# A change to a kernel

A Trainium2 kernel in raw Bass. Each change is traced through the code before it is run; then its result is given, and at the end why.

## The inputs

From the reference program:

~~~python
kernel_name = 'mk_dlrm_tower_d1_rec_r8_974bc6'
~~~

The reference program's inputs, by name, type and shape:

~~~text
dense_ctx: float32 [1024, 16]
ids: int32 [1024, 32]
tbl_0: float32 [125000, 64]
tbl_1: float32 [1000, 64]
tbl_2: float32 [1250, 64]
tbl_3: float32 [1000, 64]
tbl_4: float32 [1250, 64]
tbl_5: float32 [12500, 64]
tbl_6: float32 [1250, 64]
tbl_7: float32 [12500, 64]
tbl_8: float32 [1250, 64]
tbl_9: float32 [1000, 64]
tbl_10: float32 [1000, 64]
tbl_11: float32 [1000, 64]
tbl_12: float32 [1250, 64]
tbl_13: float32 [1250, 64]
tbl_14: float32 [125000, 64]
tbl_15: float32 [125000, 64]
tbl_16: float32 [12500, 64]
tbl_17: float32 [1000, 64]
tbl_18: float32 [12500, 64]
tbl_19: float32 [1000, 64]
tbl_20: float32 [1000, 64]
tbl_21: float32 [1000, 64]
tbl_22: float32 [1000, 64]
tbl_23: float32 [12500, 64]
tbl_24: float32 [12500, 64]
tbl_25: float32 [12500, 64]
tbl_26: float32 [1250, 64]
tbl_27: float32 [1250, 64]
tbl_28: float32 [1000, 64]
tbl_29: float32 [1250, 64]
tbl_30: float32 [1000, 64]
tbl_31: float32 [1250, 64]
W_top1: float32 [544, 512]
b_top1: float32 [512]
W_top2: float32 [512, 256]
b_top2: float32 [256]
W_top3: float32 [256, 1]
L0_rec_kernels: float32 [496, 64, 64]
~~~

## The kernel

This version passes the check below.

~~~python
from contextlib import ExitStack
import concourse.bass as bass
from concourse import mybir
SAMPLES, FEATURES, DIM = 1024, 32, 64
PAIRS = FEATURES * (FEATURES - 1) // 2
DENSE = 16
HIN, H1, H2 = FEATURES + PAIRS + DENSE, 512, 256
ROWS = 128
TILES = SAMPLES // ROWS
GF = 4
GROUPS = FEATURES // GF
GCOLS = GF * DIM
BANK = 512
BANK_PAIRS = BANK // DIM
UNIT_PAIRS = 16
UNIT_COLS = UNIT_PAIRS * DIM
Y_SLOTS = 3
T_SLOTS = 3
XT_SLOTS = 4
XT_AHEAD = 3
BLOCKS = 2
CHUNK_PAIRS = 16
CHUNK_COLS = CHUNK_PAIRS * DIM
CHUNKS = PAIRS // CHUNK_PAIRS
K_SLOTS = 3
KB = -(-HIN // 128)
KLAST = HIN - (KB - 1) * 128
ACT_SHARE = 0.33
EXTRAS = 5
def first_pair(i):
    return i * (FEATURES - 1) - i * (i - 1) // 2
def plan_units():
    steps = []
    for r in range(GROUPS):
        g = GROUPS - 1 - r
        rows = [i for i in range(GF * g + GF - 1, GF * g - 1, -1) if i < FEATURES - 1]
        units, small = [], []
        def close():
            if small:
                p0 = first_pair(small[-1])
                units.append((p0, sum(FEATURES - 1 - i for i in small),
                              [(i, i + 1, FEATURES - 1 - i, first_pair(i) - p0) for i in reversed(small)]))
                small.clear()
        for i in rows:
            n = FEATURES - 1 - i
            if sum(FEATURES - 1 - k for k in small) + n > UNIT_PAIRS:
                close()
            if n <= UNIT_PAIRS:
                small.append(i)
            else:
                half = (n + 1) // 2
                units.append((first_pair(i), half, [(i, i + 1, half, 0)]))
                units.append((first_pair(i) + half, n - half, [(i, i + 1 + half, n - half, 0)]))
        close()
        steps.append(units)
    return steps
STEPS = plan_units()
UNITS = [(r, unit) for r, step in enumerate(STEPS) for unit in step]
UPT = len(UNITS)
assert UPT % Y_SLOTS == 0 and UPT % T_SLOTS == 0
FIRST_UNIT = [sum(len(s) for s in STEPS[:r]) for r in range(GROUPS)]
ACT_PAIRS = [round(unit[1] * ACT_SHARE) for _, unit in UNITS]
ACT_SUMS = [sum(1 for a in ACT_PAIRS[:u + 1] if a) for u in range(UPT)]
APT = ACT_SUMS[-1]
CHUNK_OF = [(PAIRS - 1 - unit[0]) // CHUNK_PAIRS for _, unit in UNITS]
def tower_kernel(nc, dense_ctx, ids, tables, W1, b1, W2, b2, W3, K, out):
    f32, f32r, i32 = mybir.dt.float32, mybir.dt.float32r, mybir.dt.int32
    ALU = mybir.AluOpType
    ACT = mybir.ActivationFunctionType
    X_AXIS = mybir.AxisListType.X
    ids_v = ids.rearrange("(t p) f -> t p f", p=ROWS)
    dense_v = dense_ctx.rearrange("(t p) c -> t p c", p=ROWS)
    out_v = out.rearrange("(m k p) o -> m p (k o)", k=2, p=ROWS)
    ctx = ExitStack()
    with ctx:
        def sb(name, shape, dt):
            return ctx.enter_context(nc.sbuf_tensor(name, shape, dt))
        def ps(name, cols):
            return ctx.enter_context(nc.psum_tensor(name, [128, cols], f32))
        def sem(name):
            return ctx.enter_context(nc.semaphore(name))
        k_split = sb("k_split", [128, PAIRS * DIM], f32r)
        x = sb("x", [128, 2, FEATURES * DIM], f32)
        x_hi = sb("x_hi", [128, BLOCKS, GF, 2, DIM], f32r)
        x_lo = sb("x_lo", [128, BLOCKS, GF, 2, DIM], f32r)
        xt_hi = sb("xt_hi", [128, XT_SLOTS, GF, ROWS], f32r)
        xt_lo = sb("xt_lo", [128, XT_SLOTS, GF, ROWS], f32r)
        prod = sb("prod", [128, T_SLOTS, UNIT_COLS], f32)
        h_in = sb("h_in", [128, 2, HIN], f32)
        scratch = sb("scratch", [128, K_SLOTS * CHUNK_COLS], f32)
        hin_t = scratch[:, 0:KB * 256].rearrange("p (k b) -> p k b", k=KB)
        h1_t = scratch[:, KB * 256:KB * 256 + 4 * 256].rearrange("p (k b) -> p k b", k=4)
        h2_t = scratch[:, KB * 256 + 4 * 256:KB * 256 + 6 * 256].rearrange("p (k b) -> p k b", k=2)
        w1 = sb("w1", [128, KB, H1], f32)
        w2 = sb("w2", [128, H1 // 128, H2], f32)
        w3 = sb("w3", [128, H2 // 128], f32)
        bias1 = sb("bias1", [128, H1 // 128], f32)
        bias2 = sb("bias2", [128, H2 // 128], f32)
        ids_sb = sb("ids_sb", [128, 2, FEATURES], i32)
        ident = sb("ident", [128, 128], f32)
        ident_r = sb("ident_r", [128, 128], f32r)
        y_out = sb("y_out", [128, 2], f32)
        y = [ps(f"y{n}", UNIT_COLS) for n in range(Y_SLOTS)]
        aux_a, aux_b = ps("aux_a", BANK), ps("aux_b", BANK)
        ident_made = sem("ident_made")
        ident_ready = sem("ident_ready")
        k_in = [sem(f"k_in{n}") for n in range(K_SLOTS)]
        k_hi_done = sem("k_hi_done")
        k_ready = sem("k_ready")
        weights_in = sem("weights_in")
        ids_in = [sem(f"ids_in{n}") for n in range(2)]
        gathered = [[sem(f"gathered{k}_{r}") for r in range(GROUPS)] for k in range(2)]
        x_hi_done = sem("x_hi_done")
        x_lo_done = sem("x_lo_done")
        xt_filled = sem("xt_filled")
        xt_ready = sem("xt_ready")
        y_ready = sem("y_ready")
        prod_done = sem("prod_done")
        dve_summed = sem("dve_summed")
        act_summed = sem("act_summed")
        z_done = sem("z_done")
        dense_in = [sem(f"dense_in{n}") for n in range(2)]
        mlp_filled = sem("mlp_filled")
        mlp_drained = sem("mlp_drained")
        out_done = sem("out_done")
        block = ctx.enter_context(nc.Block())
        def wait(eng, semaphore, value):
            if not isinstance(value, int) or value > 0:
                eng.wait_ge(semaphore, value)
        def turned_of(m, half):
            return m * EXTRAS + 1 + half
        def layer(m, n):
            return m * EXTRAS + 2 + n
        def twice(cols):
            return cols.rearrange("b (f k d) -> b f k d", f=GF, k=1).to_broadcast([128, GF, 2, DIM])
        def pairs_of_tiles(eng, body):
            body(0, True, False)
            with eng.Fori(1, TILES // 2 - 1) as m:
                body(m, False, False)
            body(TILES // 2 - 1, False, True)
        @block.sync
        def _(sp):
            for c in range(CHUNKS):
                if c >= K_SLOTS:
                    sp.wait_ge(k_ready, c - K_SLOTS + 1)
                p0 = PAIRS - (c + 1) * CHUNK_PAIRS
                src = K[p0:p0 + CHUNK_PAIRS].rearrange("p d e -> d p e")
                s = c % K_SLOTS
                for lane in (0, DIM):
                    dst = scratch[lane:lane + DIM, s * CHUNK_COLS:(s + 1) * CHUNK_COLS]
                    sp.dma_start(dst.rearrange("d (p e) -> d p e", e=DIM), src).then_inc(k_in[s], 16)
            full = (KB - 1) * 128
            sp.dma_start(w1[:, 0:KB - 1, :], W1[0:full].rearrange("(k p) n -> p k n", p=128)).then_inc(weights_in, 16)
            sp.dma_start(w1[0:KLAST, KB - 1, :], W1[full:HIN]).then_inc(weights_in, 16)
            sp.dma_start(w2[:, :, :], W2.rearrange("(k p) n -> p k n", p=128)).then_inc(weights_in, 16)
            sp.dma_start(w3[:, :], W3.rearrange("(k p) o -> p (k o)", p=128), allow_slow_non_contiguous=True).then_inc(weights_in, 16)
            sp.dma_start(bias1[:, :], b1.rearrange("(k p) -> p k", p=128), allow_slow_non_contiguous=True).then_inc(weights_in, 16)
            sp.dma_start(bias2[:, :], b2.rearrange("(k p) -> p k", p=128), allow_slow_non_contiguous=True).then_inc(weights_in, 16)
            def body(m, first, last):
                for k in range(2):
                    if not first:
                        sp.wait_ge(mlp_filled, turned_of(m - 1, k))
                    sp.dma_start(h_in[:, k, FEATURES + PAIRS:HIN], dense_v[2 * m + k]).then_inc(dense_in[k], 16)
                if not first:
                    store(m - 1)
            def store(m):
                sp.wait_ge(mlp_drained, layer(m, 3))
                sp.dma_start(out_v[m], y_out[:, :], allow_slow_non_contiguous=True).then_inc(out_done, 16)
            pairs_of_tiles(sp, body)
            store(TILES // 2 - 1)
            sp.wait_ge(out_done, 16 * (TILES // 2))
        @block.gpsimd
        def _(pool):
            nc.gpsimd.memset(ident[:, :], 0.0).then_inc(ident_made, 1)
            pool.wait_ge(ident_made, 1)
            nc.gpsimd.affine_select(out=ident[:, :], in_=ident[:, :], compare_op=ALU.not_equal, fill=1.0,
                                    base=0, pattern=[[-1, 128]], channel_multiplier=1).then_inc(ident_made, 1)
            def load_ids(t, k):
                pool.dma_start(ids_sb[:, k, :], ids_v[t]).then_inc(ids_in[k], 16)
            def gather(k, r):
                g = GROUPS - 1 - r
                for f in range(GF * g, GF * g + GF):
                    nc.gpsimd.indirect_dma_start(
                        x[:, k, f * DIM:(f + 1) * DIM], None, tables[f],
                        bass.IndirectOffsetOnAxis(ap=ids_sb[:, k, f:f + 1], axis=0)).then_inc(gathered[k][r], 16)
            def low_part(m, k, r):
                q = (2 * m + k) * GROUPS + r
                g = GROUPS - 1 - r
                wait(pool, gathered[k][r], (m + 1) * 16 * GF)
                wait(pool, x_hi_done, q + 1)
                wait(pool, xt_filled, q + 1 - BLOCKS)
                nc.gpsimd.tensor_tensor(x_lo[:, r % BLOCKS], twice(x[:, k, g * GCOLS:(g + 1) * GCOLS]),
                                        x_hi[:, r % BLOCKS].bitcast(f32), ALU.subtract).then_inc(x_lo_done, 1)
            def next_tile(m, k, m2, k2, more):
                if more:
                    load_ids(2 * m + k + 2, k)
                wait(pool, ids_in[k2], (m2 + 1) * 16)
                before = 2 * m2 + k2 - 1
                wait(pool, prod_done, (before) * UPT)
                wait(pool, z_done, before)
                pool.nop(nofuse=True)
                for r in range(GROUPS // 2):
                    gather(k2, r)
                low_part(m2, k2, 0)
                gather(k2, 4)
                low_part(m2, k2, 1)
                gather(k2, 5)
                low_part(m2, k2, 2)
                gather(k2, 6)
                gather(k2, 7)
                low_part(m2, k2, 3)
                for r in range(4, GROUPS):
                    low_part(m2, k2, r)
            load_ids(0, 0)
            load_ids(1, 1)
            pool.wait_ge(ids_in[0], 16)
            for r in range(GROUPS + 1):
                if r < GROUPS:
                    gather(0, r)
                if r:
                    low_part(0, 0, r - 1)
            def body(m, first, last):
                next_tile(m, 0, m, 1, not last)
                if not last:
                    next_tile(m, 1, m + 1, 0, True)
            pairs_of_tiles(pool, body)
        @block.tensor
        def _(pe):
            def transpose_x(m, k, r, behind_mlp):
                q = (2 * m + k) * GROUPS + r
                wait(pe, x_lo_done, q + 1)
                wait(pe, xt_ready, q)
                if behind_mlp is not None:
                    pe.wait_ge(mlp_drained, behind_mlp)
                for part, bank in ((x_hi, aux_a), (x_lo, aux_b)):
                    for f in range(GF):
                        rows = part[:, r % BLOCKS, f].rearrange("b k d -> b (k d)")
                        last = nc.tensor.matmul(bank[:, f * ROWS:(f + 1) * ROWS], rows, ident_r[:, :],
                                                start=True, stop=True)
                last.then_inc(xt_filled, 1)
            def units(m, k, r, first):
                t = 2 * m + k
                q = t * GROUPS + r
                wait(pe, xt_ready, q + 1)
                for n, (p0, pairs, segments) in enumerate(STEPS[r]):
                    u = FIRST_UNIT[r] + n
                    if first and k == 0:
                        pe.wait_ge(k_ready, CHUNK_OF[u] + 1)
                    wait(pe, prod_done, t * UPT + u + 1 - Y_SLOTS)
                    dst = y[u % Y_SLOTS]
                    for i, _, count, place in segments:
                        cuts = [place] + [c for c in (BANK_PAIRS,) if place < c < place + count] + [place + count]
                        for part in (xt_hi, xt_lo):
                            for a, b in zip(cuts, cuts[1:]):
                                last = nc.tensor.matmul(
                                    dst[:, a * DIM:b * DIM], part[:, r % XT_SLOTS, i % GF, :],
                                    k_split[:, (p0 + a) * DIM:(p0 + b) * DIM],
                                    start=part is xt_hi, stop=part is xt_lo)
                    last.then_inc(y_ready, 1)
            def transpose_h(m, k):
                t = 2 * m + k
                wait(pe, dve_summed, (t + 1) * UPT)
                wait(pe, act_summed, (t + 1) * APT)
                wait(pe, z_done, t + 1)
                wait(pe, dense_in[k], (m + 1) * 16)
                for b in range(KB - 1):
                    nc.tensor.transpose(aux_a[:, b * ROWS:(b + 1) * ROWS], h_in[:, k, b * 128:(b + 1) * 128], ident[:, :])
                nc.tensor.transpose(aux_b[0:KLAST, 0:ROWS], h_in[:, k, (KB - 1) * 128:HIN], ident[:, :])\
                    .then_inc(mlp_filled, 1)
            def layer1(m):
                pe.wait_ge(mlp_drained, turned_of(m, 1))
                for n in range(H1 // 128):
                    dst = (aux_a, aux_b)[n // 2][:, n % 2 * 256:n % 2 * 256 + 256]
                    for b in range(KB):
                        rows = 128 if b < KB - 1 else KLAST
                        last = nc.tensor.matmul(dst, w1[0:rows, b, n * 128:(n + 1) * 128], hin_t[0:rows, b, :],
                                                start=b == 0, stop=b == KB - 1)
                last.then_inc(mlp_filled, 1)
            def layer2(m):
                pe.wait_ge(mlp_drained, layer(m, 1))
                for n in range(H2 // 128):
                    for b in range(H1 // 128):
                        last = nc.tensor.matmul(aux_a[:, n * 256:(n + 1) * 256], w2[:, b, n * 128:(n + 1) * 128],
                                                h1_t[:, b, :], start=b == 0, stop=b == H1 // 128 - 1)
                last.then_inc(mlp_filled, 1)
            def layer3(m):
                pe.wait_ge(mlp_drained, layer(m, 2))
                for k in range(2):
                    for b in range(H2 // 128):
                        last = nc.tensor.matmul(aux_a[:, k:k + 1], h2_t[:, b, k * ROWS:(k + 1) * ROWS],
                                                w3[:, b:b + 1], start=b == 0, stop=b == H2 // 128 - 1)
                last.then_inc(mlp_filled, 1)
            def body(m, first, last):
                behind = None
                for s in range(2 * GROUPS):
                    k, r = divmod(s, GROUPS)
                    units(m, k, r, first)
                    a = s + XT_AHEAD
                    if a < 2 * GROUPS:
                        transpose_x(m, a // GROUPS, a % GROUPS, behind)
                        behind = None
                    elif not last:
                        transpose_x(m + 1, 0, a % GROUPS, behind)
                        behind = None
                    now = (2 * m + (s + XT_AHEAD) // GROUPS) * GROUPS + (s + XT_AHEAD) % GROUPS + 1
                    if k == 0 and r >= 4 and not first:
                        wait(pe, xt_ready, now)
                        if r == 4:
                            transpose_h(m - 1, 1)
                            behind = turned_of(m - 1, 1)
                        else:
                            (layer1, layer2, layer3)[r - 5](m - 1)
                            behind = layer(m - 1, r - 4)
                    if k == 1 and r == 4:
                        wait(pe, xt_ready, now)
                        transpose_h(m, 0)
                        behind = turned_of(m, 0)
            pe.wait_ge(ident_ready, 1)
            for r in range(XT_AHEAD):
                transpose_x(0, 0, r, None)
            pe.wait_ge(ident_made, 2)
            body(0, True, False)
            pe.wait_ge(weights_in, 6 * 16)
            with pe.Fori(1, TILES // 2 - 1) as m:
                body(m, False, False)
            body(TILES // 2 - 1, False, True)
            m = TILES // 2 - 1
            transpose_h(m, 1)
            layer1(m)
            layer2(m)
            layer3(m)
        @block.vector
        def _(dve):
            dve.wait_ge(ident_made, 2)
            nc.vector.tensor_copy(ident_r[:, :], ident[:, :]).then_inc(ident_ready, 1)
            split = [0]
            def split_k(upto):
                while split[0] <= min(upto, CHUNKS - 1):
                    c = split[0]
                    split[0] += 1
                    p0 = PAIRS - (c + 1) * CHUNK_PAIRS
                    cols = k_split[DIM:128, p0 * DIM:p0 * DIM + CHUNK_COLS]
                    s = c % K_SLOTS
                    dve.wait_ge(k_hi_done, c + 1)
                    nc.vector.tensor_tensor(cols, scratch[DIM:128, s * CHUNK_COLS:(s + 1) * CHUNK_COLS],
                                            cols.bitcast(f32), ALU.subtract).then_inc(k_ready, 1)
            def sum_unit(t, k, u):
                p0, pairs, _ = UNITS[u][1]
                mine = pairs - ACT_PAIRS[u]
                dve.wait_ge(prod_done, t * UPT + u + 1)
                nc.vector.tensor_reduce(
                    h_in[:, k, FEATURES + p0:FEATURES + p0 + mine],
                    prod[:, u % T_SLOTS, 0:mine * DIM].rearrange("b (p e) -> b p e", e=DIM),
                    X_AXIS, ALU.add).then_inc(dve_summed, 1)
            def body(m, first, last):
                for k in range(2):
                    t = 2 * m + k
                    if not first:
                        dve.wait_ge(mlp_filled, turned_of(m - 1, k))
                    for u, (r, (p0, pairs, segments)) in enumerate(UNITS):
                        if first and k == 0:
                            split_k(CHUNK_OF[min(u + 3, UPT - 1)])
                        if u == FIRST_UNIT[r]:
                            dve.wait_ge(gathered[k][r], (m + 1) * 16 * GF)
                        dve.wait_ge(y_ready, t * UPT + u + 1)
                        before = u - T_SLOTS
                        wait(dve, act_summed, t * APT + ACT_SUMS[before] if before >= 0
                             else (t - 1) * APT + ACT_SUMS[before + UPT])
                        wait(dve, dve_summed, t * UPT + before + 1)
                        for n, (i, j, count, place) in enumerate(segments):
                            cols = slice(place * DIM, (place + count) * DIM)
                            done = nc.vector.tensor_tensor(prod[:, u % T_SLOTS, cols], y[u % Y_SLOTS][:, cols],
                                                           x[:, k, j * DIM:(j + count) * DIM], ALU.mult)
                        done.then_inc(prod_done, 1)
                        if u:
                            sum_unit(t, k, u - 1)
                    nc.vector.tensor_reduce(h_in[:, k, 0:FEATURES], x[:, k, :].rearrange("b (f e) -> b f e", e=DIM),
                                            X_AXIS, ALU.add).then_inc(z_done, 1)
                    sum_unit(t, k, UPT - 1)
            pairs_of_tiles(dve, body)
        @block.scalar
        def _(act):
            split = [0]
            def split_k(upto):
                while split[0] <= min(upto, CHUNKS - 1):
                    c = split[0]
                    split[0] += 1
                    p0 = PAIRS - (c + 1) * CHUNK_PAIRS
                    s = c % K_SLOTS
                    act.wait_ge(k_in[s], (c // K_SLOTS + 1) * 32)
                    nc.scalar.activation(k_split[:, p0 * DIM:p0 * DIM + CHUNK_COLS],
                                         scratch[:, s * CHUNK_COLS:(s + 1) * CHUNK_COLS], ACT.Copy)\
                        .then_inc(k_hi_done, 1)
            def high_part(m, k, r):
                q = (2 * m + k) * GROUPS + r
                g = GROUPS - 1 - r
                wait(act, gathered[k][r], (m + 1) * 16 * GF)
                wait(act, xt_filled, q + 1 - BLOCKS)
                wait(act, x_lo_done, q + 1 - BLOCKS)
                nc.scalar.activation(x_hi[:, r % BLOCKS], twice(x[:, k, g * GCOLS:(g + 1) * GCOLS]), ACT.Copy)\
                    .then_inc(x_hi_done, 1)
            def keep_x(m, k, r, first):
                q = (2 * m + k) * GROUPS + r
                wait(act, xt_filled, q + 1)
                nc.scalar.activation(xt_hi[:, r % XT_SLOTS, :, :].rearrange("p f b -> p (f b)"), aux_a[:, :], ACT.Copy)
                nc.scalar.activation(xt_lo[:, r % XT_SLOTS, :, :].rearrange("p f b -> p (f b)"), aux_b[:, :], ACT.Copy)\
                    .then_inc(xt_ready, 1)
            def sum_units(m, k, r, first):
                t = 2 * m + k
                for n, (p0, pairs, _) in enumerate(STEPS[r]):
                    u = FIRST_UNIT[r] + n
                    if first and k == 0:
                        split_k(CHUNK_OF[min(u + 5, UPT - 1)])
                    if not ACT_PAIRS[u]:
                        continue
                    act.wait_ge(prod_done, t * UPT + u + 1)
                    for p in range(pairs - ACT_PAIRS[u], pairs):
                        cols = prod[:, u % T_SLOTS, p * DIM:(p + 1) * DIM]
                        done = nc.scalar.activation(cols, cols, ACT.Copy,
                                                    accum_out=h_in[:, k, FEATURES + p0 + p:FEATURES + p0 + p + 1])
                    done.then_inc(act_summed, 1)
            def keep_h(m, k):
                act.wait_ge(mlp_filled, turned_of(m, k))
                nc.scalar.activation(hin_t[:, 0:KB - 1, k * ROWS:(k + 1) * ROWS],
                                     aux_a[:, :].rearrange("p (b c) -> p b c", b=KB - 1), ACT.Copy)
                nc.scalar.activation(hin_t[0:KLAST, KB - 1, k * ROWS:(k + 1) * ROWS], aux_b[0:KLAST, 0:ROWS], ACT.Copy)\
                    .then_inc(mlp_drained, 1)
            def relu1(m):
                act.wait_ge(mlp_filled, layer(m, 1))
                for n in range(H1 // 128):
                    src = (aux_a, aux_b)[n // 2][:, n % 2 * 256:n % 2 * 256 + 256]
                    done = nc.scalar.activation(h1_t[:, n, :], src, ACT.Relu, bias=bias1[:, n:n + 1])
                done.then_inc(mlp_drained, 1)
            def relu2(m):
                act.wait_ge(mlp_filled, layer(m, 2))
                for n in range(H2 // 128):
                    done = nc.scalar.activation(h2_t[:, n, :], aux_a[:, n * 256:(n + 1) * 256], ACT.Relu,
                                                bias=bias2[:, n:n + 1])
                done.then_inc(mlp_drained, 1)
            def keep_y(m):
                act.wait_ge(mlp_filled, layer(m, 3))
                wait(act, out_done, m * 16)
                nc.scalar.activation(y_out[:, :], aux_a[:, 0:2], ACT.Copy).then_inc(mlp_drained, 1)
            def body(m, first, last):
                for s in range(2 * GROUPS):
                    k, r = divmod(s, GROUPS)
                    a = s + XT_AHEAD + 1
                    if a < 2 * GROUPS:
                        high_part(m, a // GROUPS, a % GROUPS)
                    elif not last:
                        high_part(m + 1, 0, a % GROUPS)
                    if r == 0 and not first:
                        act.wait_ge(mlp_filled, turned_of(m - 1, k))
                    sum_units(m, k, r, first)
                    a = s + XT_AHEAD
                    if a < 2 * GROUPS:
                        keep_x(m, a // GROUPS, a % GROUPS, first)
                    elif not last:
                        keep_x(m + 1, 0, a % GROUPS, first)
                    if k == 0 and r >= 4 and not first:
                        if r == 4:
                            keep_h(m - 1, 1)
                        else:
                            (relu1, relu2, keep_y)[r - 5](m - 1)
                    if k == 1 and r == 4:
                        keep_h(m, 0)
            high_part(0, 0, 0)
            high_part(0, 0, 1)
            split_k(CHUNK_OF[2])
            keep_x(0, 0, 0, True)
            high_part(0, 0, 2)
            keep_x(0, 0, 1, True)
            high_part(0, 0, 3)
            keep_x(0, 0, 2, True)
            body(0, True, False)
            act.wait_ge(weights_in, 6 * 16)
            with act.Fori(1, TILES // 2 - 1) as m:
                body(m, False, False)
            body(TILES // 2 - 1, False, True)
            m = TILES // 2 - 1
            keep_h(m, 1)
            relu1(m)
            relu2(m)
            keep_y(m)
_INS = ["dense_ctx", "ids"] + [f"tbl_{f}" for f in range(32)] + ["W_top1", "b_top1", "W_top2", "b_top2", "W_top3",
                                                                "L0_rec_kernels"]
_OUT = ((1024, 1), "float32")
def kernel(**inputs):
    import numpy as _np
    import concourse.bacc as _bacc
    from concourse import mybir as _mybir
    from concourse.bass_utils import run_bass_kernel_spmd as _run
    nc = _bacc.Bacc("TRN2", target_bir_lowering=False, num_devices=1)
    arrays, args = {}, {}
    for name in _INS:
        a = _np.ascontiguousarray(inputs[name])
        arrays[f"in_{name}_dram"] = a
        args[name] = nc.dram_tensor(f"in_{name}_dram", a.shape, _mybir.dt.from_np(a.dtype), kind="ExternalInput").ap()
    out = nc.dram_tensor("out_0_dram", _OUT[0], _mybir.dt.from_np(_np.dtype(_OUT[1])), kind="ExternalOutput").ap()
    tower_kernel(nc, args["dense_ctx"], args["ids"], [args[f"tbl_{f}"] for f in range(32)], args["W_top1"],
                 args["b_top1"], args["W_top2"], args["b_top2"], args["W_top3"], args["L0_rec_kernels"], out)
    r = _run(nc, [arrays], core_ids=[0])
    return r.results[0]["out_0_dram"]
~~~

## The check

Each version is built for the chip and then run in the instruction-level simulator with its race detector on. The run must end, and the outputs must be finite and agree with the reference within bounds. A version can fail by a data race, a semaphore race, a deadlock, NaN or inf, wrong values, a read of memory that it has not written, or a refusal by the build. The simulator fills memory that was never written with NaN and refuses most reads of bytes that still belong to an earlier tile.

## Change 1, to the kernel above

~~~diff
--- before.py
+++ after.py
@@ -17,7 +17,6 @@
 Y_SLOTS = 3
 T_SLOTS = 3
 XT_SLOTS = 4
-XT_AHEAD = 3
 BLOCKS = 2
 CHUNK_PAIRS = 16
 CHUNK_COLS = CHUNK_PAIRS * DIM
@@ -26,7 +25,8 @@
 KB = -(-HIN // 128)
 KLAST = HIN - (KB - 1) * 128
 ACT_SHARE = 0.33
-EXTRAS = 5
+L1_PIECES, L2_PIECES = H1 // 128, H2 // 128
+MLP_USES = 2 + L1_PIECES + L2_PIECES + 1
 def first_pair(i):
     return i * (FEATURES - 1) - i * (i - 1) // 2
 def plan_units():
@@ -62,7 +62,16 @@
 ACT_PAIRS = [round(unit[1] * ACT_SHARE) for _, unit in UNITS]
 ACT_SUMS = [sum(1 for a in ACT_PAIRS[:u + 1] if a) for u in range(UPT)]
 APT = ACT_SUMS[-1]
+TURN_AT = [29 - UPT, 33 - UPT, 37 - UPT, 1, 4, 8, 13, 20]
+HIGH_AT = [max(TURN_AT[r] - 6, (TURN_AT + [p - UPT for p in TURN_AT])[r - 2] - 1) for r in range(GROUPS)]
+HIGH_AT[0], HIGH_AT[1] = TURN_AT[0] - 6, TURN_AT[1] - 6
+MLP_AT = [[(10, ("h", 1)), (15, ("l1", 0)), (17, ("l1", 1)), (22, ("l1", 2)), (24, ("l1", 3)), (26, ("l2", 0)),
+           (31, ("l2", 1)), (35, ("l3", 0))], [(10, ("h", 0))]]
 CHUNK_OF = [(PAIRS - 1 - unit[0]) // CHUNK_PAIRS for _, unit in UNITS]
+def plan_tile(k):
+    aux = sorted([(p % UPT, ("x", int(p < 0), r)) for r, p in enumerate(TURN_AT)] + MLP_AT[k])
+    high = sorted(((p % UPT, (int(p < 0), r)) for r, p in enumerate(HIGH_AT)), key=lambda e: (e[0], -e[1][0], e[1][1]))
+    return aux, high
 def tower_kernel(nc, dense_ctx, ids, tables, W1, b1, W2, b2, W3, K, out):
     f32, f32r, i32 = mybir.dt.float32, mybir.dt.float32r, mybir.dt.int32
     ALU = mybir.AluOpType
@@ -128,9 +137,10 @@
             if not isinstance(value, int) or value > 0:
                 eng.wait_ge(semaphore, value)
         def turned_of(m, half):
-            return m * EXTRAS + 1 + half
-        def layer(m, n):
-            return m * EXTRAS + 2 + n
+            return m * MLP_USES + 1 + half
+        def part_of(m, part):
+            kind, n = part
+            return m * MLP_USES + 1 + n + {"h": 0, "l1": 2, "l2": 2 + L1_PIECES, "l3": 2 + L1_PIECES + L2_PIECES}[kind]
         def twice(cols):
             return cols.rearrange("b (f k d) -> b f k d", f=GF, k=1).to_broadcast([128, GF, 2, DIM])
         def pairs_of_tiles(eng, body):
@@ -164,7 +174,7 @@
                 if not first:
                     store(m - 1)
             def store(m):
-                sp.wait_ge(mlp_drained, layer(m, 3))
+                sp.wait_ge(mlp_drained, part_of(m, ("l3", 0)))
                 sp.dma_start(out_v[m], y_out[:, :], allow_slow_non_contiguous=True).then_inc(out_done, 16)
             pairs_of_tiles(sp, body)
             store(TILES // 2 - 1)
@@ -191,72 +201,79 @@
                 wait(pool, xt_filled, q + 1 - BLOCKS)
                 nc.gpsimd.tensor_tensor(x_lo[:, r % BLOCKS], twice(x[:, k, g * GCOLS:(g + 1) * GCOLS]),
                                         x_hi[:, r % BLOCKS].bitcast(f32), ALU.subtract).then_inc(x_lo_done, 1)
-            def next_tile(m, k, m2, k2, more):
+            def next_rows(m, k, m2, k2, more):
                 if more:
                     load_ids(2 * m + k + 2, k)
                 wait(pool, ids_in[k2], (m2 + 1) * 16)
                 before = 2 * m2 + k2 - 1
-                wait(pool, prod_done, (before) * UPT)
+                wait(pool, prod_done, before * UPT)
                 wait(pool, z_done, before)
                 pool.nop(nofuse=True)
-                for r in range(GROUPS // 2):
-                    gather(k2, r)
-                low_part(m2, k2, 0)
-                gather(k2, 4)
-                low_part(m2, k2, 1)
-                gather(k2, 5)
-                low_part(m2, k2, 2)
-                gather(k2, 6)
-                gather(k2, 7)
-                low_part(m2, k2, 3)
-                for r in range(4, GROUPS):
-                    low_part(m2, k2, r)
+            def tile(m, k, m2, k2, more, first, last):
+                if not first:
+                    low_part(m, k, 3)
+                    low_part(m, k, 4)
+                if not last:
+                    next_rows(m, k, m2, k2, more)
+                    gather(k2, 0)
+                if not first:
+                    low_part(m, k, 5)
+                if not last:
+                    gather(k2, 1)
+                if not first:
+                    low_part(m, k, 6)
+                if not last:
+                    gather(k2, 2)
+                    gather(k2, 3)
+                low_part(m, k, 7)
+                if not last:
+                    gather(k2, 4)
+                    gather(k2, 5)
+                    gather(k2, 6)
+                    low_part(m2, k2, 0)
+                    gather(k2, 7)
+                    low_part(m2, k2, 1)
+                    low_part(m2, k2, 2)
             load_ids(0, 0)
             load_ids(1, 1)
             pool.wait_ge(ids_in[0], 16)
-            for r in range(GROUPS + 1):
-                if r < GROUPS:
-                    gather(0, r)
+            for r in range(GROUPS):
+                gather(0, r)
                 if r:
                     low_part(0, 0, r - 1)
             def body(m, first, last):
-                next_tile(m, 0, m, 1, not last)
-                if not last:
-                    next_tile(m, 1, m + 1, 0, True)
+                tile(m, 0, m, 1, not last, first, False)
+                tile(m, 1, m + 1, 0, not last, False, last)
             pairs_of_tiles(pool, body)
         @block.tensor
         def _(pe):
-            def transpose_x(m, k, r, behind_mlp):
+            def transpose_x(m, k, r):
                 q = (2 * m + k) * GROUPS + r
                 wait(pe, x_lo_done, q + 1)
-                wait(pe, xt_ready, q)
-                if behind_mlp is not None:
-                    pe.wait_ge(mlp_drained, behind_mlp)
                 for part, bank in ((x_hi, aux_a), (x_lo, aux_b)):
                     for f in range(GF):
                         rows = part[:, r % BLOCKS, f].rearrange("b k d -> b (k d)")
                         last = nc.tensor.matmul(bank[:, f * ROWS:(f + 1) * ROWS], rows, ident_r[:, :],
                                                 start=True, stop=True)
                 last.then_inc(xt_filled, 1)
-            def units(m, k, r, first):
+            def make_y(m, k, u, first):
                 t = 2 * m + k
-                q = t * GROUPS + r
-                wait(pe, xt_ready, q + 1)
-                for n, (p0, pairs, segments) in enumerate(STEPS[r]):
-                    u = FIRST_UNIT[r] + n
-                    if first and k == 0:
-                        pe.wait_ge(k_ready, CHUNK_OF[u] + 1)
-                    wait(pe, prod_done, t * UPT + u + 1 - Y_SLOTS)
-                    dst = y[u % Y_SLOTS]
-                    for i, _, count, place in segments:
-                        cuts = [place] + [c for c in (BANK_PAIRS,) if place < c < place + count] + [place + count]
-                        for part in (xt_hi, xt_lo):
-                            for a, b in zip(cuts, cuts[1:]):
-                                last = nc.tensor.matmul(
-                                    dst[:, a * DIM:b * DIM], part[:, r % XT_SLOTS, i % GF, :],
-                                    k_split[:, (p0 + a) * DIM:(p0 + b) * DIM],
-                                    start=part is xt_hi, stop=part is xt_lo)
-                    last.then_inc(y_ready, 1)
+                r, (p0, pairs, segments) = UNITS[u]
+                if u == FIRST_UNIT[r]:
+                    wait(pe, xt_ready, t * GROUPS + r + 1)
+                if first and k == 0:
+                    pe.wait_ge(k_ready, CHUNK_OF[u] + 1)
+                wait(pe, prod_done, t * UPT + u + 1 - Y_SLOTS)
+                dst = y[u % Y_SLOTS]
+                for i, _, count, place in segments:
+                    cuts = [place] + [c for c in (BANK_PAIRS,) if place < c < place + count] + [place + count]
+                    for part in (xt_hi, xt_lo):
+                        for a, b in zip(cuts, cuts[1:]):
+                            last = nc.tensor.matmul(
+                                dst[:, a * DIM:b * DIM], part[:, r % XT_SLOTS, i % GF, :],
+                                k_split[:, (p0 + a) * DIM:(p0 + b) * DIM],
+                                start=part is xt_hi, stop=part is xt_lo)
+                last.then_inc(y_ready, 1)
             def transpose_h(m, k):
                 t = 2 * m + k
                 wait(pe, dve_summed, (t + 1) * UPT)
@@ -267,68 +284,69 @@
                     nc.tensor.transpose(aux_a[:, b * ROWS:(b + 1) * ROWS], h_in[:, k, b * 128:(b + 1) * 128], ident[:, :])
                 nc.tensor.transpose(aux_b[0:KLAST, 0:ROWS], h_in[:, k, (KB - 1) * 128:HIN], ident[:, :])\
                     .then_inc(mlp_filled, 1)
-            def layer1(m):
-                pe.wait_ge(mlp_drained, turned_of(m, 1))
-                for n in range(H1 // 128):
-                    dst = (aux_a, aux_b)[n // 2][:, n % 2 * 256:n % 2 * 256 + 256]
-                    for b in range(KB):
-                        rows = 128 if b < KB - 1 else KLAST
-                        last = nc.tensor.matmul(dst, w1[0:rows, b, n * 128:(n + 1) * 128], hin_t[0:rows, b, :],
-                                                start=b == 0, stop=b == KB - 1)
+            def layer1(m, n):
+                if n == 0:
+                    pe.wait_ge(mlp_drained, turned_of(m, 1))
+                for b in range(KB):
+                    rows = 128 if b < KB - 1 else KLAST
+                    last = nc.tensor.matmul(aux_a[:, 0:256], w1[0:rows, b, n * 128:(n + 1) * 128],
+                                            hin_t[0:rows, b, :], start=b == 0, stop=b == KB - 1)
                 last.then_inc(mlp_filled, 1)
-            def layer2(m):
-                pe.wait_ge(mlp_drained, layer(m, 1))
-                for n in range(H2 // 128):
-                    for b in range(H1 // 128):
-                        last = nc.tensor.matmul(aux_a[:, n * 256:(n + 1) * 256], w2[:, b, n * 128:(n + 1) * 128],
-                                                h1_t[:, b, :], start=b == 0, stop=b == H1 // 128 - 1)
+            def layer2(m, n):
+                if n == 0:
+                    pe.wait_ge(mlp_drained, part_of(m, ("l1", L1_PIECES - 1)))
+                for b in range(H1 // 128):
+                    last = nc.tensor.matmul(aux_a[:, 0:256], w2[:, b, n * 128:(n + 1) * 128],
+                                            h1_t[:, b, :], start=b == 0, stop=b == H1 // 128 - 1)
                 last.then_inc(mlp_filled, 1)
-            def layer3(m):
-                pe.wait_ge(mlp_drained, layer(m, 2))
+            def layer3(m, _):
+                pe.wait_ge(mlp_drained, part_of(m, ("l2", L2_PIECES - 1)))
                 for k in range(2):
                     for b in range(H2 // 128):
                         last = nc.tensor.matmul(aux_a[:, k:k + 1], h2_t[:, b, k * ROWS:(k + 1) * ROWS],
                                                 w3[:, b:b + 1], start=b == 0, stop=b == H2 // 128 - 1)
                 last.then_inc(mlp_filled, 1)
+            mlp = {"h": transpose_h, "l1": layer1, "l2": layer2, "l3": layer3}
             def body(m, first, last):
-                behind = None
-                for s in range(2 * GROUPS):
-                    k, r = divmod(s, GROUPS)
-                    units(m, k, r, first)
-                    a = s + XT_AHEAD
-                    if a < 2 * GROUPS:
-                        transpose_x(m, a // GROUPS, a % GROUPS, behind)
-                        behind = None
-                    elif not last:
-                        transpose_x(m + 1, 0, a % GROUPS, behind)
-                        behind = None
-                    now = (2 * m + (s + XT_AHEAD) // GROUPS) * GROUPS + (s + XT_AHEAD) % GROUPS + 1
-                    if k == 0 and r >= 4 and not first:
-                        wait(pe, xt_ready, now)
-                        if r == 4:
-                            transpose_h(m - 1, 1)
-                            behind = turned_of(m - 1, 1)
-                        else:
-                            (layer1, layer2, layer3)[r - 5](m - 1)
-                            behind = layer(m - 1, r - 4)
-                    if k == 1 and r == 4:
-                        wait(pe, xt_ready, now)
-                        transpose_h(m, 0)
-                        behind = turned_of(m, 0)
+                before = ("x", 0, 2)
+                for k in range(2):
+                    aux, _ = plan_tile(k)
+                    for u in range(UPT + 1):
+                        for _, part in [e for e in aux if e[0] == u]:
+                            if part[0] == "x" and part[1] and last and k:
+                                continue
+                            if part[0] != "x" and first and k == 0:
+                                continue
+                            if before[0] == "x":
+                                wait(pe, xt_ready, (2 * m + before[1]) * GROUPS + before[2] + 1)
+                            else:
+                                pe.wait_ge(mlp_drained, part_of(m - 1 + k, before))
+                            if part[0] == "x":
+                                ahead = k + part[1]
+                                transpose_x(m + ahead // 2, ahead % 2, part[2])
+                                before = ("x", ahead, part[2])
+                            else:
+                                mlp[part[0]](m - 1 + k, part[1])
+                                before = part
+                        if u < UPT:
+                            make_y(m, k, u, first)
             pe.wait_ge(ident_ready, 1)
-            for r in range(XT_AHEAD):
-                transpose_x(0, 0, r, None)
+            for r in range(3):
+                wait(pe, xt_ready, r)
+                transpose_x(0, 0, r)
             pe.wait_ge(ident_made, 2)
             body(0, True, False)
             pe.wait_ge(weights_in, 6 * 16)
             with pe.Fori(1, TILES // 2 - 1) as m:
                 body(m, False, False)
-            body(TILES // 2 - 1, False, True)
             m = TILES // 2 - 1
-            transpose_h(m, 1)
-            layer1(m)
-            layer2(m)
-            layer3(m)
+            body(m, False, True)
+            before = None
+            for part in [("h", 1)] + [part for _, part in MLP_AT[0][1:]]:
+                if before:
+                    pe.wait_ge(mlp_drained, part_of(m, before))
+                mlp[part[0]](m, part[1])
+                before = part
         @block.vector
         def _(dve):
             dve.wait_ge(ident_made, 2)
@@ -399,89 +417,78 @@
                 wait(act, x_lo_done, q + 1 - BLOCKS)
                 nc.scalar.activation(x_hi[:, r % BLOCKS], twice(x[:, k, g * GCOLS:(g + 1) * GCOLS]), ACT.Copy)\
                     .then_inc(x_hi_done, 1)
-            def keep_x(m, k, r, first):
+            def keep_x(m, k, r):
                 q = (2 * m + k) * GROUPS + r
                 wait(act, xt_filled, q + 1)
                 nc.scalar.activation(xt_hi[:, r % XT_SLOTS, :, :].rearrange("p f b -> p (f b)"), aux_a[:, :], ACT.Copy)
                 nc.scalar.activation(xt_lo[:, r % XT_SLOTS, :, :].rearrange("p f b -> p (f b)"), aux_b[:, :], ACT.Copy)\
                     .then_inc(xt_ready, 1)
-            def sum_units(m, k, r, first):
-                t = 2 * m + k
-                for n, (p0, pairs, _) in enumerate(STEPS[r]):
-                    u = FIRST_UNIT[r] + n
-                    if first and k == 0:
-                        split_k(CHUNK_OF[min(u + 5, UPT - 1)])
-                    if not ACT_PAIRS[u]:
-                        continue
-                    act.wait_ge(prod_done, t * UPT + u + 1)
-                    for p in range(pairs - ACT_PAIRS[u], pairs):
-                        cols = prod[:, u % T_SLOTS, p * DIM:(p + 1) * DIM]
-                        done = nc.scalar.activation(cols, cols, ACT.Copy,
-                                                    accum_out=h_in[:, k, FEATURES + p0 + p:FEATURES + p0 + p + 1])
-                    done.then_inc(act_summed, 1)
+            def sum_unit(m, k, u, first):
+                if first and k == 0:
+                    split_k(CHUNK_OF[min(u + 5, UPT - 1)])
+                if not ACT_PAIRS[u]:
+                    return
+                p0, pairs, _ = UNITS[u][1]
+                act.wait_ge(prod_done, (2 * m + k) * UPT + u + 1)
+                for p in range(pairs - ACT_PAIRS[u], pairs):
+                    cols = prod[:, u % T_SLOTS, p * DIM:(p + 1) * DIM]
+                    done = nc.scalar.activation(cols, cols, ACT.Copy,
+                                                accum_out=h_in[:, k, FEATURES + p0 + p:FEATURES + p0 + p + 1])
+                done.then_inc(act_summed, 1)
             def keep_h(m, k):
                 act.wait_ge(mlp_filled, turned_of(m, k))
                 nc.scalar.activation(hin_t[:, 0:KB - 1, k * ROWS:(k + 1) * ROWS],
                                      aux_a[:, :].rearrange("p (b c) -> p b c", b=KB - 1), ACT.Copy)
                 nc.scalar.activation(hin_t[0:KLAST, KB - 1, k * ROWS:(k + 1) * ROWS], aux_b[0:KLAST, 0:ROWS], ACT.Copy)\
                     .then_inc(mlp_drained, 1)
-            def relu1(m):
-                act.wait_ge(mlp_filled, layer(m, 1))
-                for n in range(H1 // 128):
-                    src = (aux_a, aux_b)[n // 2][:, n % 2 * 256:n % 2 * 256 + 256]
-                    done = nc.scalar.activation(h1_t[:, n, :], src, ACT.Relu, bias=bias1[:, n:n + 1])
-                done.then_inc(mlp_drained, 1)
-            def relu2(m):
-                act.wait_ge(mlp_filled, layer(m, 2))
-                for n in range(H2 // 128):
-                    done = nc.scalar.activation(h2_t[:, n, :], aux_a[:, n * 256:(n + 1) * 256], ACT.Relu,
-                                                bias=bias2[:, n:n + 1])
-                done.then_inc(mlp_drained, 1)
-            def keep_y(m):
-                act.wait_ge(mlp_filled, layer(m, 3))
+            def relu1(m, n):
+                act.wait_ge(mlp_filled, part_of(m, ("l1", n)))
+                nc.scalar.activation(h1_t[:, n, :], aux_a[:, 0:256], ACT.Relu, bias=bias1[:, n:n + 1])\
+                    .then_inc(mlp_drained, 1)
+            def relu2(m, n):
+                act.wait_ge(mlp_filled, part_of(m, ("l2", n)))
+                nc.scalar.activation(h2_t[:, n, :], aux_a[:, 0:256], ACT.Relu, bias=bias2[:, n:n + 1])\
+                    .then_inc(mlp_drained, 1)
+            def keep_y(m, _):
+                act.wait_ge(mlp_filled, part_of(m, ("l3", 0)))
                 wait(act, out_done, m * 16)
                 nc.scalar.activation(y_out[:, :], aux_a[:, 0:2], ACT.Copy).then_inc(mlp_drained, 1)
+            mlp = {"h": keep_h, "l1": relu1, "l2": relu2, "l3": keep_y}
             def body(m, first, last):
-                for s in range(2 * GROUPS):
-                    k, r = divmod(s, GROUPS)
-                    a = s + XT_AHEAD + 1
-                    if a < 2 * GROUPS:
-                        high_part(m, a // GROUPS, a % GROUPS)
-                    elif not last:
-                        high_part(m + 1, 0, a % GROUPS)
-                    if r == 0 and not first:
-                        act.wait_ge(mlp_filled, turned_of(m - 1, k))
-                    sum_units(m, k, r, first)
-                    a = s + XT_AHEAD
-                    if a < 2 * GROUPS:
-                        keep_x(m, a // GROUPS, a % GROUPS, first)
-                    elif not last:
-                        keep_x(m + 1, 0, a % GROUPS, first)
-                    if k == 0 and r >= 4 and not first:
-                        if r == 4:
-                            keep_h(m - 1, 1)
-                        else:
-                            (relu1, relu2, keep_y)[r - 5](m - 1)
-                    if k == 1 and r == 4:
-                        keep_h(m, 0)
+                for k in range(2):
+                    aux, high = plan_tile(k)
+                    for u in range(UPT):
+                        for _, (ahead, r) in [e for e in high if e[0] == u]:
+                            if ahead and last and k:
+                                continue
+                            high_part(m + (k + ahead) // 2, (k + ahead) % 2, r)
+                        for _, part in [e for e in aux if e[0] == u + 1 or e[0] == 0 == u]:
+                            if part[0] == "x":
+                                if part[1] and last and k:
+                                    continue
+                                keep_x(m + (k + part[1]) // 2, (k + part[1]) % 2, part[2])
+                            elif not (first and k == 0):
+                                mlp[part[0]](m - 1 + k, part[1])
+                        if u == 0 and not first:
+                            act.wait_ge(mlp_filled, turned_of(m - 1, k))
+                        sum_unit(m, k, u, first)
             high_part(0, 0, 0)
             high_part(0, 0, 1)
             split_k(CHUNK_OF[2])
-            keep_x(0, 0, 0, True)
+            keep_x(0, 0, 0)
             high_part(0, 0, 2)
-            keep_x(0, 0, 1, True)
+            keep_x(0, 0, 1)
             high_part(0, 0, 3)
-            keep_x(0, 0, 2, True)
+            keep_x(0, 0, 2)
+            high_part(0, 0, 4)
             body(0, True, False)
             act.wait_ge(weights_in, 6 * 16)
             with act.Fori(1, TILES // 2 - 1) as m:
                 body(m, False, False)
-            body(TILES // 2 - 1, False, True)
             m = TILES // 2 - 1
-            keep_h(m, 1)
-            relu1(m)
-            relu2(m)
-            keep_y(m)
+            body(m, False, True)
+            for part in [("h", 1)] + [part for _, part in MLP_AT[0][1:]]:
+                mlp[part[0]](m, part[1])
 _INS = ["dense_ctx", "ids"] + [f"tbl_{f}" for f in range(32)] + ["W_top1", "b_top1", "W_top2", "b_top2", "W_top3",
                                                                 "L0_rec_kernels"]
 _OUT = ((1024, 1), "float32")
~~~

### Trace

**1. The diff in order.**
- Constants: `XT_AHEAD` and `EXTRAS` go. `MLP_USES` = 2+4+2+1 = 9. `TURN_AT`, `MLP_AT` and `plan_tile` place aux-bank work by unit number, and `HIGH_AT` places the `high_part` calls.
- `part_of` replaces `layer`, numbering `mlp_filled` and `mlp_drained`. The sync store follows it.
- Pool: `next_tile` becomes `next_rows` plus `tile`. The prologue loses `low_part(0,0,7)`. Touches `ids_sb`, `x`, `x_lo`, `gathered`, `ids_in`.
- PE: `transpose_x` loses its `xt_ready` and `behind_mlp` waits. `make_y` works per unit. Layers 1 and 2 run in pieces through `aux_a[:, 0:256]`. `body` tracks `before`.
- ACT: `keep_x`, `sum_unit`, `relu1`, `relu2` and `body` are re-sliced to match, and the prologue gains `high_part(0,0,4)`.

**2. The numbers.** Units per step are 1, 2, 4, 4, 7, 8, 8, 8, so `UPT` = 42 and `FIRST_UNIT` = [0,1,3,7,11,18,26,34]. `TURN_AT` = [-13,-9,-5,1,4,8,13,20], that is, positions 29, 33, 37 of the previous tile, then 1, 4, 8, 13, 20. `HIGH_AT` = [-19,-15,-11,-5,-2,2,7,14], that is, 23, 27, 31, 37, 40 of the previous tile, then 2, 7, 14. MLP positions (10, 15, 17, 22, 24, 26, 31, 35) collide with none of the turns.

**3. Are the `xt` slots free when refilled?** r=4 refills slot 0 at position 4, after unit 0. r=5 refills slot 1 at 8, after units 1-2. r=6 at 13 follows units 3-6, and r=7 at 20 follows units 7-10. The next tile's r=0, 1, 2 at 29, 33, 37 follow units through 17, 25, 33, and its r=3 at position 1 follows unit 41. The Trainium skill's TensorE page states that matmuls complete in program order, so `xt_filled` on a transpose covers the earlier readers.

**4. Are aux banks drained before reuse?** Body m starts with `before = ("x", 0, 2)`, waiting `xt_ready` ≥ 16m+3. The previous body ended on (m,0,2), which is the same count. After MLP work the wait is `part_of(m - 1 + k, before)`: h gives 9m+1 and 9m+2, l1 gives +3..6, l2 +7 and +8, l3 +9, matching issue order. Each k ends on an x part, so `before` never carries an MLP name into another k. At the tail `before = None`, but unit 34's `wait(pe, xt_ready, t * GROUPS + r + 1)` already covers the last aux fill, r=7. Closed.

**5. MLP data.** `layer1` n=0 waits for the turned halves, `layer2` n=0 for l1 piece 3, and `layer3` for l2 piece 1. Every piece is drained before the next fill of `aux_a[:, 0:256]`, so a piece's `start` clears nothing live. Next use of `hin_t` is `keep_h(m,0)`, which waits on an `mlp_filled` value above all of layer 3 of m-1. `y_out` keeps its `out_done` wait. `h_in` keeps the `turned_of` waits of SP, DVE and ACT.

**6. Deadlock between ACT and PE?** ACT serves position p at u=p-1, before `sum_unit(p-1)`; PE issues p after `make_y(p-1)`. In tile 0 at u=0, `keep_x` r=3 needs PE past unit 0, which needs `k_ready` ≥ 1. DVE has chunks 0 and 1 from ACT's prologue and so gives that before blocking on chunk 2. ACT then reaches `split_k(CHUNK_OF[5])` = 3. It moves.

**7. Deadlock through Pool?** The x_lo order is 0..6 in the prologue, 7, then next 0, 1, 2, then 3, 4, 5, 6, 7. `low_part` r=5 sits behind `wait(pool, prod_done, before * UPT)`, with before = t. Finishing tile t-1 needs `x_lo` of t only through r=2 (position 37), already issued. ACT's high 3 and 4 at 37 and 40 need gathers 3 and 4, also issued earlier. High r waits `xt_filled` for r-2: r=5 at u=2 needs the turn at 1, and next r=2 at 31 needs the turn at 29. No cycle.

**8. Is `x` free for the gathers?** Slot k2 held tile t-1; `prod_done` ≥ 42t and `z_done` ≥ t cover DVE. The last units of t-1 depend on `x_lo` and `x_hi` of r=7, so high and low readers are covered through the chain.

**9. Is `ids_sb` free for `load_ids`?** The writer is `pool.dma_start(ids_sb[:, k, :], ids_v[t])`. The readers are the 32 indirect DMAs with `ap=ids_sb[:, k, f:f + 1]`. Before the change, `low_part(...,7)` preceded every such `load_ids`, and its `wait(pool, gathered[k][r], ...)` with r=7 closed the last four readers.

Now the prologue ends `gather(0, 7)`, `low_part(0, 0, 6)`. The first `tile` skips lows 3 and 4 and calls `next_rows(0,0,0,1,True)`, whose first line is `load_ids(2, 0)`. Waits seen by Pool so far: `ident_made` ≥ 1, `ids_in[0]` ≥ 16, `gathered[0][0..6]` ≥ 64, `x_hi_done` ≥ 7, `xt_filled` ≥ 5. None carries `gathered[0][7]`: ACT waits for it at high 7 (u=14), DVE at unit 34, Pool at low 7 after the load.

**10. A middle trip.** At m=1, k=0 the gathers of tile 2 were issued in tile 1, gather 7 before lows 1 and 2. Then lows 3 and 4 wait on groups 3 and 4, and `load_ids(4, 0)` follows. Groups 5, 6 and 7 are unwaited by Pool here. Waits on `prod_done` come after the load and concern tile 1. The overwrite is unordered again.

**11. Does queue order close it?** The Trainium skill's DMA page says that two DMAs through the same engine are not ordered and that the completion semaphore is the ordering an author has. Q7 cores generate descriptors, so the index may be consumed at issue, before the later load starts; that would make reads of overwritten ids unlikely physically. The page does not say when the index is read. The kernel orders its own same-engine overwrite on DVE with `wait(dve, dve_summed, t * UPT + before + 1)`; no counterpart exists here.

**12. Weighing.** Aux banks, `xt` slots, counts and cycles close. The remaining fault is the index reload against gather r=7 of the same half, met in the first trip of Pool's body. Values would probably survive, since indices are consumed early, so a detector report is the likelier result than wrong numbers. The forecast is a data race on `ids_sb`, with real doubt over whether the index read counts until the gather completes.

Verdict before the run: it fails with a data race (chance of passing: 40 in 100).

### Result

The version failed with a data race.

~~~text
RaceCondition: Single-core race (core 0)
WRITE(ids_sb) without proper synchronization with prior op READ(ids_sb) that updates gathered0_7 to 16, but this WRITE only waited on gathered0_7 >= 0. The current op is SDMA packets on SWDGE queue 0 (qPoolDynamic) engines 0,1,2,3,4,5,6,7,8,9,10,11,12,13,14,15 (#34 on engine 0).
Prior Instruction I-316 :  PL DMACopy out=[dt.float32@x_set:[[4096, 128], [1, 64]]] in=[dt.float32@in_tbl_0_dram_set:[[64, 125000], [1, 64]], dt.int32@ids_sb_set:[[64, 128], [1, 1]], R[Pool_last_index_314]] queue=qPoolDynamic mode=Copy oob_is_err=True cce_op=AluOpType.bypass single_packet=False ant_dge_precooked=False  update:S[gathered0_7]+=16
Current Instruction I-330 :  PL DMACopy out=[dt.int32@ids_sb_set:[[64, 128], [1, 32]]] in=[dt.int32@in_ids_dram_set+8192:[[32, 128], [1, 32]]] queue=qPoolDynamic mode=Copy oob_is_err=True cce_op=AluOpType.bypass single_packet=False ant_dge_precooked=False  update:S[ids_in0]+=16
~~~

## Trying a fix

Steps 9 and 10 found it: I-330 is `load_ids(2, 0)`, I-316 a `gather(0, 7)` read, with Pool's wait on `gathered0_7` still 0. Waits on all eight groups ahead of the load order it; placing it behind `low_part(m, k, 7)` supplies them in every trip.

~~~diff
--- before.py
+++ after.py
@@ -203,6 +203,4 @@
                                         x_hi[:, r % BLOCKS].bitcast(f32), ALU.subtract).then_inc(x_lo_done, 1)
             def next_rows(m, k, m2, k2, more):
-                if more:
-                    load_ids(2 * m + k + 2, k)
                 wait(pool, ids_in[k2], (m2 + 1) * 16)
                 before = 2 * m2 + k2 - 1
@@ -227,4 +225,6 @@
                     gather(k2, 3)
                 low_part(m, k, 7)
+                if more:
+                    load_ids(2 * m + k + 2, k)
                 if not last:
                     gather(k2, 4)
~~~

By the moved load, Pool has waited for 64 times m+1 on all eight semaphores of that half, through lows 0 to 7. The loaded ids are first needed in the next call of `tile`, and `low_part(m, k, 7)` waits on nothing that needs them, so no cycle appears. The `ids_in` counts stay. The remaining risk is a second race in the reworked schedule that this early report hid. Chance of passing: 85 in 100.

The patched version passed the check.

The run confirms that the patched schedule passes with the reload moved; it was not run on a chip. The patch cures the fault, since eight completion waits now precede each reload. It gives up the early load, ahead of `gather(k2, 0)` to `gather(k2, 3)`, and leaves `m`, `k` and `more` unused in `next_rows`. Waits on groups 5 to 7 before the load in `next_rows` would be another mend (not run).

## Why change 1 failed

A reload of an index buffer must be ordered after the reads of the gathers that use it. The message gives as the reason that this write only waited on `gathered0_7` >= 0, where the prior read updates it to 16. The Trainium skill's DMA page names the completion semaphore as the ordering an author has. In the kernel before, `low_part` with r=7 ended each tile's work ahead of the reload and held the last of the eight waits. How early a chip consumes the indices is open, so harm there is unclear (not run).

The trace in hindsight. Steps 9 and 10 decided it, and their counts hold. The result settles the doubt of steps 11 and 12 as far as the check goes: it counts this index read as open against a reload on all 16 engines, because Pool had not waited for the gather's completion. Step 11 is too broad where it takes two DMAs through one engine as not ordered at all: within one ring a later packet's write comes after an earlier packet's read, but that did not order this pair. "Values would probably survive" in step 12 is a guess and not run.

The first run stopped before the later trips of step 10, where groups 5 to 7 were unwaited. The patched version orders those trips too. It passed, so no second fault showed behind the first, which agrees with steps 4 to 8.

To carry over. When a reload of an index buffer is moved relative to indirect DMAs that read it, list every gather issued from that buffer and find, before the reload, a wait on the issuing queue or an explicit drain of GpSimd that implies each one's completion, directly or through another engine's semaphore. Here the waits sat inside a compute helper, the delayed `low_part` calls: r=7 in the first `tile` call, r=5 to 7 in the later ones.
